# A change to a kernel

A Trainium2 kernel in raw Bass. Each change is traced through the code before it is run; then its result is given, and at the end why.

## The inputs

From the reference program:

~~~python
kernel_name = 'mk_conv_attn_hybrid_d4_conv_nchw512_r4_017889'
~~~

The reference program's inputs, by name, type and shape:

~~~text
x: float32 [8, 128, 16, 16]
L0_conv_Wq: float32 [16, 128]
L0_conv_bq: float32 [16]
L0_conv_Wk: float32 [16, 128]
L0_conv_bk: float32 [16]
L0_conv_Wv: float32 [128, 128]
L0_conv_bv: float32 [128]
L0_conv_gamma: float32 [1]
L0_conv_Wf: float32 [128, 128]
L0_conv_bn_w: float32 [128]
L0_conv_bn_b: float32 [128]
L0_conv_bn_mean: float32 [128]
L0_conv_bn_var: float32 [128]
L1_conv_Wq: float32 [64, 128]
L1_conv_bq: float32 [64]
L1_conv_Wk: float32 [64, 128]
L1_conv_bk: float32 [64]
L1_conv_Wv: float32 [128, 128]
L1_conv_bv: float32 [128]
L1_conv_Ws: float32 [16, 128]
L1_conv_bs: float32 [16]
L1_conv_We: float32 [16, 128]
L1_conv_be: float32 [16]
L2_attn_Wq: float32 [128, 128]
L2_attn_bq: float32 [128]
L2_attn_Wk: float32 [128, 128]
L2_attn_bk: float32 [128]
L2_attn_Wv: float32 [128, 128]
L2_attn_bv: float32 [128]
L2_attn_Wo: float32 [128, 128]
L2_attn_bo: float32 [128]
L2_ffn_gate_w: float32 [128, 8]
L2_ffn_gate_b: float32 [8]
L2_ffn_w1: float32 [8, 128, 512]
L2_ffn_b1: float32 [8, 512]
L2_ffn_w2: float32 [8, 512, 128]
L2_ffn_b2: float32 [8, 128]
L3_attn_Wq: float32 [128, 128]
L3_attn_Wkv: float32 [128, 256]
L3_attn_Wo: float32 [128, 128]
L3_attn_bo: float32 [128]
L3_ffn_router_w: float32 [128, 8]
L3_ffn_w1: float32 [8, 128, 256]
L3_ffn_w2: float32 [8, 256, 128]
L3_ffn_w3: float32 [8, 128, 256]
~~~

## The kernel

This version passes the check below. Parts that the changes do not touch are left out, as marked.

~~~python
from contextlib import ExitStack
import numpy as np
import concourse.bass as bass
from concourse import mybir
F32 = mybir.dt.float32
F32R = mybir.dt.float32r
BF16 = mybir.dt.bfloat16
ALU = mybir.AluOpType
ACT = mybir.ActivationFunctionType
AX = mybir.AxisListType
P = 128
B = 8
N = 256
S = N // P
T = B * N
H, DH = 8, 16
KD = 16
QK1 = 64
E = 8
TOPK = 2
F2 = 512
F3 = 256
CH = 512
NCH = T // CH
BLK = B * P
FREE_W = 2
FREE_ACC = 2
FREE_H = 3
FREE_Y = NCH + 1
BN_EPS = 1e-5
LN_EPS = 1e-5
PACK = [
# ... lines 33 to 40 left out
AT = {}
# ... lines 42 to 45 left out
NPACK = _at
class Chain:
    def __init__(self, engine, sem):
        self.engine, self.sem, self.base, self.n, self.total = engine, sem, None, 0, 0
    def done(self, ins):
        ins.then_inc(self.sem, 1)
        self.n += 1
        return ins
    def wait(self):
        if self.base is None:
            self.engine.wait_ge(self.sem, self.total + self.n)
        else:
            self.engine.wait_ge(self.sem, self.base + self.n)
    def loop(self, i, per):
        self.total += self.n
        self.base, self.n, self.per = i * per + self.total, 0, per
# ... lines 62 to 65 left out
def build(nc, a, out):
    ctx = ExitStack()
    with ctx:
        def sb(name, shape, dt=F32):
            return ctx.enter_context(nc.sbuf_tensor(name, shape, dt))
        def sem(name):
            return ctx.enter_context(nc.semaphore(name))
        ps = ctx.enter_context(nc.psum_tensor("ps", [P, 8, CH], F32))
        def psb(bank):
            return ps[:, bank, :].bitcast(BF16)
        w = sb("w", [P, NPACK])
        def wc(name, lo=0, hi=None, rows=P):
            x, y = AT[name]
            return w[0:rows, x + lo:(y if hi is None else x + hi)]
# ... lines 80 to 88 left out
        lnT = sb("lnT", [P, S, BLK])
        xH = sb("xH", [P, T], F32R)
        xL = sb("xL", [P, T], F32R)
        acc = sb("acc", [P, T])
        gd = nc.dram_tensor("gates_scratch", [2, E, T], F32, kind="Internal").ap()
        wb2 = sb("wb2", [P, B, 2 * P])
        bb2 = sb("bb2", [P, B, 3 * P])
        room = ExitStack()
        def own(name, shape, dt=F32):
            return room.enter_context(nc.sbuf_tensor(name, shape, dt))
# ... lines 99 to 127 left out
        chv, chp = Chain(None, dve_s), Chain(None, pool_s)
# ... lines 129 to 137 left out
        def _(sp):
            early = AT["bias1"][1]
            sp.dma_start(w[:, 0:early], a["pack"][:, 0:early]).then_inc(s_w, 16)
            def images_in(p, i):
                sp.dma_start(xs[:, p, :].rearrange("c (b n) -> c b n", b=2),
                             a["x"][bass.ds(2 * i, 2)].rearrange("b c n -> c b n")).then_inc(m[f"xs{p}"], 16)
            images_in(0, 0)
            images_in(1, 1)
            sp.dma_start(w[:, early:], a["pack"][:, early:]).then_inc(s_w2, 16)
            for p in range(2):
                sp.wait_ge(m["fp"], p + 1)
                images_in(p, 2 + p)
        @block.gpsimd
        def _(pool):
            chp.engine = pool
            chp.done(pool.memset(halfs[:], -0.5))
            pool.wait_ge(s_w, 16)
            chp.done(pool.tensor_scalar(bn_s[:], wc("bn_var"), BN_EPS, None, ALU.add))
            chp.wait()
            chp.done(pool.tensor_tensor(bn_inv[:], bn_s[:], halfs[:, 0:1], ALU.pow))
            chp.wait()
            pool.tensor_tensor(bn_s[:], wc("bn_w"), bn_inv[:], ALU.mult).then_inc(s_set_p, 1)
            pool.wait_ge(s_w2, 16)
            for dst, plain, swapped in ((wb2, "Wqkv2", "Wqk2r"), (bb2, "bqkv2", "bqk2r")):
                for i, (c_, s_) in enumerate((("cosq", "sinq"), ("cosk", "sink"))):
                    def heads(name):
                        return wc(name, i * P, (i + 1) * P).rearrange("p (h d) -> p h d", h=H)[:, None].to_broadcast([P, B, H, DH])
                    def angle(name):
                        return wc(name).rearrange("p (b d) -> p b d", b=B)[:, :, None].to_broadcast([P, B, H, DH])
                    o = dst[:, :, i * P:(i + 1) * P].rearrange("p b (h d) -> p b h d", h=H)
                    turned = rtmp[:].rearrange("p b (h d) -> p b h d", h=H)
                    chp.done(pool.tensor_tensor(o, heads(plain), angle(c_), ALU.mult))
                    chp.done(pool.tensor_tensor(turned, heads(swapped), angle(s_), ALU.mult))
                    chp.wait()
                    chp.done(pool.tensor_tensor(o, o, turned, ALU.add))
                    chp.wait()
            chp.done(pool.tensor_copy(bb2[:, :, 2 * P:], wc("bqkv2", 2 * P, 3 * P)[:, None].to_broadcast([P, B, P])))
            chp.wait()
            pool.memset(acc[:], 0.0).then_inc(s_rot, 1)
# ... lines 177 to 246 left out
        def _(act):
            act.wait_ge(s_set_v, 3)
            act.preload_act_table(ACT.Exp)
            def values(p, i):
                act.wait_ge(m["vtp"], i + 1)
                act.activation(vT0[:, p], bank(p, 2).rearrange("p (a b) -> p a b", a=4), ACT.Copy).then_inc(m["vt0"], 1)
            def exponentials(p, i):
                act.wait_ge(m["nm"], i + 1)
                for c in range(4):
                    act.activation(A0[:, p, c, :], bank(p, c // 2)[:, (c % 2) * N:(c % 2 + 1) * N], ACT.Exp,
                                   bias=nm0[:, p, c:c + 1], accum_out=sm0[:, p, c:c + 1]).then_inc(m["ex"], 1)
            def copy(p, i):
                act.wait_ge(m["atp"], 2 * i + 1)
                act.activation(AT0[:, p, 0:2, :], bank(p, 2).rearrange("p (a b) -> p a b", a=2), ACT.Copy).then_inc(m["at0a"], 1)
            def norm_relu(p, i):
                act.wait_ge(m["fp"], i + 1)
                act.activation(x1[:, p, :], bank(p, 0), ACT.Relu, bias=bn_t[:], scale=bn_s[:]).then_inc(m["x1"], 1)
            def keys1(p, i):
                act.wait_ge(m["kep"], i + 1)
                act.activation(ke1[:, p, :], bank(p, 0)[0:KD], ACT.Identity, bias=wc("be1", rows=KD)).then_inc(m["ke"], 1)
            def gate_exp(p, i):
                act.wait_ge(m["z"], i + 1)
                act.activation(g1[:, p, :], g1[:, p, :], ACT.Exp, scale=-1.0 / QK1).then_inc(m["ez"], 1)
            def exponentials1(p, i):
                act.wait_ge(m["nm1"], i + 1)
                for b in range(2):
                    act.activation(a1[:, p, b, :], bank(p, 1)[:, b * KD:(b + 1) * KD], ACT.Exp, bias=nm1[:, p, b:b + 1],
                                   accum_out=sm1[:, p, b:b + 1]).then_inc(m["ex1"], 1)
            with act.Fori(0, 2) as j:
                in_step((values, exponentials, copy, norm_relu, gate_exp, keys1, exponentials1), j)
# ... lines 277 to 295 left out
            def normalise(p, i):
                dve.wait_ge(m["ex"], 4 * i + 4)
                chv.done(dve.reciprocal(sm0[:, p, :], sm0[:, p, :]))
                chv.wait()
                dve.tensor_tensor(A0[:, p], A0[:, p], sm0[:, p, :, None].to_broadcast([P, 4, N]), ALU.mult).then_inc(m["an"], 1)
# ... lines 301 to 357 left out
        def ln_variance(dve, ch, s):
            ch.wait()
            dve.tensor_scalar(var[:, s, :], mv[:, s, :, 1], LN_EPS, None, ALU.add).then_inc(ln["var"], 1)
        def ln_pool(pool, n, s):
            pool.wait_ge(ln["var"], S * n + s + 1)
            pool.tensor_tensor(rstd[:, s, :], var[:, s, :], halfs[:], ALU.pow).then_inc(ln["rst"], 1)
        def ln_apply(dve, n, s):
            dve.wait_ge(ln["rst"], S * n + s + 1)
            for b in range(B):
                k = dve.tensor_scalar(xc[:, s, b, :], t[:, s, b, :], mv[:, s, b, 0:1], rstd[:, s, b:b + 1], ALU.subtract, ALU.mult)
            k.then_inc(ln["nrm"], 1)
        def add_bias(pool, n, name, done):
            for s in range(S):
                pool.wait_ge(ln["nrm"], S * n + s + 1)
                ts = t[:, s]
                pool.tensor_tensor(ts, ts, wc(name)[:, None].to_broadcast([P, B, P]), ALU.add).then_inc(done, 1)
        def flat(banks):
            return banks.rearrange("p a b -> p (a b)")
# ... lines 376 to 387 left out
        POOLS, PES = (1, 3, 4, 6, 7), (0, 2, 5)
# ... lines 389 to 398 left out
        def _(pool):
            for s in range(S):
                ln_pool(pool, 0, s)
            used = []
            for s in range(S):
                for which, (product, ready, count) in enumerate(((multiplied, "qkv", 2), (weighted, "pn", 1))):
                    pool.wait_ge(m2[ready], count * (s + 1))
                    for q in POOLS:
                        if len(used) >= 2:
                            pool.wait_ge(m2["red"], red_after(*used[-2]))
                        product(pool, s, q, prp[:, len(used) % 2]).then_inc(m2["pp"], 1)
                        used.append((s, which, q))
                    if s == 0 and which == 0:
                        add_bias(pool, 0, "bo2", m2["tbo"])
            ln_pool(pool, 1, 0)
        @block2.scalar
        def _(act):
            act.preload_act_table(ACT.Exp)
            ln_copies(act, 0, m2["ltp"], m2["lt"])
            for s in range(S):
                act.wait_ge(m2["ep"], s + 1)
                act.activation(sc2[:, s], sc2[:, s], ACT.Exp).then_inc(m2["e"], 1)
                act.wait_ge(m2["otp"], s + 1)
                act.activation(oT2[:, s, :], flat(ps[:, OTB2[s]:OTB2[s] + 2, :]), ACT.Copy).then_inc(m2["ot"], 1)
        @block2.tensor
        def _(pe):
            for s in range(S):
                ln_transposes(pe, 0, m2["ltp"], s)
            pe.wait_ge(s_rot, 1)
            for s in range(S):
                for g in range(2):
                    if s == 0:
                        pe.wait_ge(m2["lt"], 2 if g else 1)
                    else:
                        pe.wait_ge(m2["qkv"], g + 1)
                    for b in range(4):
                        i = 4 * g + b
                        lhsT, o = lnT[:, s, i * P:(i + 1) * P], ps[:, 4 * (1 - g) + b, :]
                        pe.matmul(o[:, 0:2 * P], lhsT, wb2[:, i, :], start=True, stop=True)
                        x = pe.matmul(o[:, 2 * P:3 * P], lhsT, wc("Wqkv2", 2 * P, 3 * P), start=True, stop=True)
                    x.then_inc(m2["qp"], 1)
            pe.wait_ge(m2["qkv"], 4)
            for s in range(S):
                for i, q in enumerate(PES):
                    pe.wait_ge(m2["pd"], len(PES) * s + i + 1)
                    o = ps[:, OTB2[s] + q // 4, (q % 4) * P:(q % 4 + 1) * P]
                    for k in range(B):
                        x = pe.matmul(o, prd[:, i % 2, k, :], ident, start=k == 0, stop=k == B - 1)
                    x.then_inc(m2["pred"], 1)
                pe.wait_ge(m2["red"], red_after(s, 1, B - 1))
                for q in range(B):
                    if q not in PES:
                        x = pe.transpose(ps[:, OTB2[s] + q // 4, (q % 4) * P:(q % 4 + 1) * P], o2[:, s, q, :], ident)
                x.then_inc(m2["otp"], 1)
                pe.wait_ge(m2["ot"], s + 1)
                for b in range(B):
                    x = pe.matmul(ps[:, FB2[s] + b // 4, (b % 4) * P:(b % 4 + 1) * P], oT2[:, s, b * P:(b + 1) * P], wc("Wo2"),
                                  start=True, stop=True)
                x.then_inc(m2["op"], 1)
        @block2.vector
        def _(dve):
# ... lines 460 to 492 left out
            def centre(s):
                dve.wait_ge(m2["red"], red_after(s, 0, B - 1))
                sc = sc2[:, s]
                chv.done(dve.tensor_reduce(mx2[:, s], sc.rearrange("p q k h -> p q h k"), AX.X, ALU.max))
                chv.wait()
                dve.tensor_tensor(sc, sc, mx2[:, s][:, :, None].to_broadcast([P, B, B, H]), ALU.subtract).then_inc(m2["ep"], 1)
            def normalise(s):
                dve.wait_ge(m2["e"], s + 1)
                chv.done(dve.tensor_reduce(mx2[:, s], sc2[:, s].rearrange("p q k h -> p q h k"), AX.X, ALU.add))
                chv.wait()
                chv.done(dve.reciprocal(mx2[:, s], mx2[:, s]))
                chv.wait()
                dve.tensor_tensor(sc2[:, s], sc2[:, s], mx2[:, s][:, :, None].to_broadcast([P, B, B, H]), ALU.mult).then_inc(m2["pn"], 1)
                dve.wait_ge(m2["pn"], s + 1)
            def add(s):
                dve.wait_ge(m2["op"], s + 1)
                dve.wait_ge(m2["tbo"], s + 1)
                ts = t[:, s]
                dve.tensor_tensor(ts, ts, ps[:, FB2[s]:FB2[s] + 2, :].rearrange("p a (b c) -> p (a b) c", c=P), ALU.add).then_inc(m2["done"], 1)
# ... lines 512 to 533 left out
            ln_apply(dve, 1, 0)
            add(1)
        gs = {n: sem("gate_" + n) for n in "ltp lt xl lgp ep e g gp gT st".split()}
        def gate_feature_major(xT, s):
            return xT[:].rearrange("p (b s n) -> p b s n", b=B, s=S)[:, :, s, :]
        def experts(layer, w_in, n_up, hid, gate_w, gate_b):
            hc = hid // P
# ... lines 541 to 543 left out
            R = S * B
# ... lines 545 to 553 left out
            G = own(f"G_{layer}", [P, 2, T])
# ... lines 555 to 558 left out
            def rounds(engine):
                for k in range(2 * NCH):
                    yield 0, k, False
                with engine.Fori(1, E // 2 - 1) as j:
                    for k in range(2 * NCH):
                        yield j, k, False
                for k in range(2 * NCH):
                    yield E // 2 - 1, k, True
# ... lines 567 to 572 left out
            def _(sp):
                def weights(j, p):
                    sp.wait_ge(z["split"], 2 * j + p + 1)
                    sp.dma_start(wraw[:, p, :], w_in[bass.ds(2 * j + p, 1)].rearrange("e p n -> p (e n)")).then_inc(zw[p][0], 16)
                def gates(j, p):
                    e = 2 * j + p
                    sp.wait_ge(z["yg"], NCH * e + 1)
                    for a_half in range(2):
                        c = slice(a_half * T // 2, (a_half + 1) * T // 2)
                        sp.dma_start(G[:, p, c], gd[layer][bass.ds(e, 1), c].to_broadcast([P, T // 2])).then_inc(zw[p][1 + a_half], 16)
                weights(0, 0)
                weights(0, 1)
                for s in range(S):
                    sp.wait_ge(gs["gT"], S * layer + s + 1)
                    sp.dma_start(gd[layer].rearrange("e (b s n) -> e b s n", b=B, s=S)[:, :, s, :],
                                 gT[:, s, :].rearrange("e (b n) -> e b n", b=B)).then_inc(gs["st"], 16)
                sp.wait_ge(gs["st"], 16 * S * (layer + 1))
                gates(0, 0)
                gates(0, 1)
                with sp.Fori(1, E // 2) as j:
                    for p in range(2):
                        weights(j, p)
                        gates(j, p)
                if layer == 1:
                    for c in range(NCH):
                        sp.wait_ge(z["acc"], (E - 1) * NCH + c + 1 + FREE_ACC)
                        sp.dma_start(out.rearrange("b c n -> c b n")[:, 2 * c:2 * c + 2, :],
                                     acc[:, c * CH:(c + 1) * CH].rearrange("c (b n) -> c b n", b=2)).then_inc(fin["st"], 16)
                    sp.wait_ge(fin["st"], 16 * NCH)
            @blk.gpsimd
            def _(pool):
                pool.sem_inc(z["split"], FREE_W)
                chp.engine = pool
                chp.done(pool.memset(cmp[:], 0.0))
                for s in range(S):
                    if layer == 1 or s == 1:
                        ln_pool(pool, nn, s)
                pool.sem_inc(z["acc"], FREE_ACC)
                def lower(j, p):
                    pool.wait_ge(z["wH"], 2 * j + p + 1)
                    pool.tensor_tensor(wL[:, p, 0:wcols], wraw[:, p, 0:wcols], wH[:, p, 0:wcols].bitcast(F32), ALU.subtract).then_inc(z["split"], 1)
                lower(0, 0)
                if layer == 1:
                    pool.wait_ge(fin["done"], NCH)
                for j, k, last in rounds(pool):
                    if k == 1:
                        lower(j, 1)
                    if k == NCH + 1 and not last:
                        lower(j + 1, 0)
                    c = k % NCH
                    pool.wait_ge(z["yg"], 2 * NCH * j + k + 1 + FREE_Y)
                    pool.tensor_tensor(acc[:, c * CH:(c + 1) * CH], acc[:, c * CH:(c + 1) * CH], yg[:, k % 2, :], ALU.add).then_inc(z["acc"], 1)
            @blk.scalar
            def _(act):
                act.preload_act_table(ACT.Exp)
                if layer == 1:
                    for c in range(NCH):
                        act.wait_ge(fin["tp"], c + 1)
                        act.activation(acc[:, c * CH:(c + 1) * CH], ps[:, 4 + c, :], ACT.Copy).then_inc(fin["done"], 1)
                for s in range(S):
                    act.wait_ge(gs["ltp"], S * layer + s + 1)
                    act.activation(lnT[:, s, :], flat(ps[:, 2 * s:2 * s + 2, :]), ACT.Copy).then_inc(gs["lt"], 1)
                act.wait_ge(gs["ep"], layer + 1)
                act.activation(pg[:], lg[:], ACT.Exp).then_inc(gs["e"], 1)
                act.preload_act_table(ACT.Gelu if layer == 0 else ACT.Silu)
                for j, k, last in rounds(act):
                    item = 2 * NCH * j + k
                    act.wait_ge(z["hl"], 2 * (item - 1) + FREE_H)
                    for h in range(hc):
                        act.wait_ge(z["hp"], item * hc + h + 1)
                        if layer == 0:
                            act.activation(hraw[:, k % 2, h, :], ps[:, h, :], ACT.Gelu,
                                           bias=bias[:, k // NCH, h:h + 1]).then_inc(z["act"], 1)
                        else:
                            act.activation(hraw[:, k % 2, h, :], ps[:, 2 * h, :], ACT.Silu).then_inc(z["act"], 1)
                    if layer == 1:
                        act.wait_ge(z["yp"], item - 1 + FREE_Y)
                        for h in range(hc):
                            act.wait_ge(z["hm"], item * hc + h + 1)
                            act.activation(hH[:, k % 2, h, :], hraw[:, k % 2, h, :], ACT.Copy).then_inc(z["hH"], 1)
                    if isinstance(j, int) and item == 0:
                        for s in range(S):
                            act.wait_ge(gs["gp"], S * layer + s + 1)
                            act.activation(gT[:, s, :].rearrange("p (a b) -> p a b", a=2), ps[0:E, 4 + 2 * s:6 + 2 * s, :], ACT.Copy).then_inc(gs["gT"], 1)
            @blk.tensor
            def _(pe):
                if layer == 1:
                    for c in range(NCH):
                        for i in range(4):
                            x = pe.transpose(ps[:, 4 + c, i * P:(i + 1) * P], t[:, i % 2, 2 * c + i // 2, :], ident)
                        x.then_inc(fin["tp"], 1)
                LGB = 6
                for s in range(S):
# ... lines 666 to 730 left out
            def _(dve):
                chv.engine = dve
                half = hc // 2
                def upper(j, p):
                    dve.wait_ge(zw[p][0], 16 * (j + 1))
                    if not isinstance(j, int) or j > 0:
                        dve.wait_ge(z["yp"], NCH * (2 * j + p - 1) + FREE_Y)
                    if layer == 0:
                        dve.tensor_copy(bias[:, p, :], wraw[:, p, wcols:])
                    dve.tensor_copy(wH[:, p, 0:wcols], wraw[:, p, 0:wcols]).then_inc(z["wH"], 1)
# ... lines 741 to 754 left out
                    dve.tensor_tensor(gate_feature_major(xL, s), lnv, gate_feature_major(xH, s).bitcast(F32), ALU.subtract).then_inc(gs["xl"], 1)
# ... lines 756 to 797 left out
                    dve.tensor_tensor(tc, tc, ps[:, 6 + c % 2, :].rearrange("p (b s c) -> p b s c", b=2, s=2), ALU.add).then_inc(fin["done"], 1)
# ... lines 799 to 818 left out
                for j, k, last in rounds(dve):
                    item = 2 * NCH * j + k
                    if layer == 1:
                        for h in range(hc):
                            dve.wait_ge(z["act"], item * hc + h + 1)
                            dve.tensor_tensor(hraw[:, k % 2, h, :], hraw[:, k % 2, h, :], ps[:, 2 * h + 1, :], ALU.mult).then_inc(z["hm"], 1)
                    if layer == 1:
                        gated_before(j, k)
                    for g in range(2):
# ... lines 828 to 833 left out
                        dve.wait_ge(z["hH"], 2 * item + g + 1)
                        dve.tensor_tensor(hL[:, k % 2, g * half:(g + 1) * half, :], src, hi.bitcast(F32), ALU.subtract).then_inc(z["hl"], 1)
                    if layer == 0:
                        gated_before(j, k)
# ... lines 838 to 850 left out
                        ln_variance(dve, chv, s)
        experts(0, a["ex2"], 1, F2, "gate2", "gateb2")
        room.close()
        wq3H, wq3L = own("wq3H", [P, 2 * P], F32R), own("wq3L", [P, 2 * P], F32R)
        wk3H, wk3L = own("wk3H", [P, 2 * P], F32R), own("wk3L", [P, 2 * P], F32R)
        wv3H, wv3L = own("wv3H", [P, P], F32R), own("wv3L", [P, P], F32R)
        wo3 = own("wo3", [P, 3, P], BF16)
        wtmp = own("wtmp", [P, P])
        q3H, q3L = own("q3H", [P, 2, N], F32R), own("q3L", [P, 2, N], F32R)
        k3H, k3S = own("k3H", [P, 2, N], F32R), own("k3S", [P, 2, N], F32R)
        v3r = own("v3r", [P, 2, S, P])
        vp3 = own("vp3", [P, B, S, H, 3, DH], BF16)
        mx3 = own("mx3", [P, H // 2, 2 * S])
        sm3 = own("sm3", [P, H // 2, 2 * S])
        smb3 = own("smb3", [P, H // 2, 2 * S], BF16)
        s3 = own("s3", [P, 2, 2 * S, N], BF16)
        p3 = own("p3", [P, 2, 2 * S, N], BF16)
        pT3 = own("pT3", [P, 2, 2, S, N], BF16)
        o3b = own("o3b", [P, S, P], BF16)
        oT3 = own("oT3", [P, N], BF16)
        m3 = {n: sem("at3_" + n) for n in
              "wh wl wr wo ltp lt xl vp vb vr v2 v prj pru prl sp sb sub ex p tp pt op o otp ot fp done tbo".split()}
        block4 = room.enter_context(nc.Block())
        QKB, TB, SB, OB = 0, 1, 2, 6
        def images(engine, step, around=None):
            for g in range(4):
                step(0, g, True)
            with engine.Fori(1, B - 2) as b:
                if around:
                    around(b)
                for g in range(4):
                    step(b, g, False)
            if around:
                around(None)
            for b in (B - 2, B - 1):
                for g in range(4):
                    step(b, g, False)
        def there(b, g):
            return not isinstance(b, int) or b < B
        def fragment(b, g, n):
            return b + (g + n) // 4, (g + n) % 4 // 2, (g + n) % 2
        def ahead(b, g, n):
            return (b, g + n) if g + n < 4 else (b + 1, g + n - 4)
        def by_head(x):
            return x.rearrange("p s (h d) -> p s h d", h=H)
        @block4.gpsimd
        def _(pool):
            for s in range(S):
                ln_pool(pool, 2, s)
            for i, (name, wh, wl) in enumerate((("Wq3", wq3H, wq3L), ("Wk3", wk3H, wk3L), ("Wv3", wv3H, wv3L))):
                pool.wait_ge(m3["wh"], i + 1)
                pool.tensor_tensor(wl[:], wc(name), wh[:].bitcast(F32), ALU.subtract).then_inc(m3["wl"], 1)
            pool.wait_ge(m3["wh"], 4)
            pool.tensor_tensor(wtmp[:], wc("Wo3"), wo3[:, 0], ALU.subtract).then_inc(m3["wr"], 1)
            pool.wait_ge(m3["wr"], 1)
            pool.wait_ge(m3["wh"], 5)
            pool.tensor_tensor(wo3[:, 2], wtmp[:], wo3[:, 1], ALU.subtract).then_inc(m3["wo"], 1)
            add_bias(pool, 2, "bo3", m3["tbo"])
            for b in range(B):
                pool.wait_ge(m3["v2"], b + 1)
                pool.tensor_tensor(vp3[:, b, :, :, 2, :], by_head(v3r[:, b % 2]), vp3[:, b, :, :, 1, :], ALU.subtract).then_inc(m3["v"], 1)
        @block4.scalar
        def _(act):
            act.preload_act_table(ACT.Exp)
            for name, wh in (("Wq3", wq3H[:]), ("Wk3", wk3H[:]), ("Wv3", wv3H[:]), ("Wo3", wo3[:, 0])):
                act.activation(wh, wc(name), ACT.Copy).then_inc(m3["wh"], 1)
            ln_copies(act, 2, m3["ltp"], m3["lt"])
            act.wait_ge(m3["wr"], 1)
            act.activation(wo3[:, 1], wtmp[:], ACT.Copy).then_inc(m3["wh"], 1)
            def upper(b, g, part, bank=QKB):
                act.wait_ge(m3["prj"], 4 * b + 2 * g + part + 1)
                dst, scale = ((q3H, DH ** -0.5), (k3H, 1.0))[part]
                act.activation(dst[:, g, :], ps[:, bank, part * N:(part + 1) * N], ACT.Copy, scale=scale).then_inc(m3["pru"], 1)
            def rounded(b, g):
                i = 4 * b + g
                act.wait_ge(m3["sp"], i + 1)
                if not (isinstance(b, int) and i < 2):
                    act.wait_ge(m3["ex"], 4 * (i - 1))
                act.activation(s3[:, g % 2], ps[:, SB + 2 * (g % 2):SB + 2 * (g % 2) + 2, :].rearrange("p a (s n) -> p (a s) n", s=2), ACT.Copy).then_inc(m3["sb"], 1)
            def exponentials(b, g):
                i = 4 * b + g
                act.wait_ge(m3["sub"], 4 * i + 4)
                if not (isinstance(b, int) and i < 2):
                    act.wait_ge(m3["tp"], i - 1)
                for r in range(4):
                    act.activation(p3[:, g % 2, r, :], s3[:, g % 2, r, :], ACT.Exp, accum_out=sm3[:, g, r:r + 1]).then_inc(m3["ex"], 1)
            def evacuate(b, g):
                i = 4 * b + g
                act.wait_ge(m3["tp"], i + 1)
                if not (isinstance(b, int) and i < 2):
                    act.wait_ge(m3["op"], i - 1)
                act.activation(pT3[:, g % 2].rearrange("p h k n -> p (h k n)"), psb(TB), ACT.Copy).then_inc(m3["pt"], 1)
            for n in range(4):
                upper(*fragment(0, 0, n), bank=n)
            for b in range(B):
                act.wait_ge(m3["vp"], b + 1)
                act.activation(vp3[:, b, :, :, 0, :], by_head(ps[:, 4 + b % 4, 0:N].rearrange("p (s c) -> p s c", s=S)),
                               ACT.Copy).then_inc(m3["vb"], 1)
            rounded(0, 0)
            rounded(0, 1)
            upper(*fragment(0, 0, 4))
            exponentials(0, 0)
            def step(b, g, first):
                if there(*ahead(b, g, 2)):
                    rounded(*ahead(b, g, 2))
                if not (first and g == 0):
                    evacuate(*((b, g - 1) if g else (b - 1, 3)))
                if there(*fragment(b, g, 5)[:2]):
                    upper(*fragment(b, g, 5))
                if there(*ahead(b, g, 1)):
                    exponentials(*ahead(b, g, 1))
            images(act, step)
            evacuate(B - 1, 3)
        @block4.tensor
        def _(pe):
            for s in range(S):
                ln_transposes(pe, 2, m3["ltp"], s)
            pe.wait_ge(m3["wl"], 3)
            pe.wait_ge(m3["wo"], 1)
            pe.wait_ge(m3["xl"], S)
            def project(b, g, part, bank=QKB):
                n = 4 * b + 2 * g + part
                if not (isinstance(b, int) and n < 4):
                    pe.wait_ge(m3["prl"], n)
                xa, xb = xH[:, bass.ds(b * N, N)], xL[:, bass.ds(b * N, N)]
                wh, wl = ((wq3H, wq3L), (wk3H, wk3L))[part]
                o, c = ps[:, bank, part * N:(part + 1) * N], slice(g * P, (g + 1) * P)
                pe.matmul(o, wh[:, c], xa, start=True, stop=False)
                pe.matmul(o, wh[:, c], xb, start=False, stop=False)
                pe.matmul(o, wl[:, c], xa, start=False, stop=True).then_inc(m3["prj"], 1)
            def scores(b, g):
                i = 4 * b + g
                if g % 2 == 0:
                    pe.wait_ge(m3["prl"], 4 * b + g + 2)
                if not (isinstance(b, int) and i < 2):
                    pe.wait_ge(m3["sb"], i - 1)
                for h in (2 * g, 2 * g + 1):
                    r, q = 32 * (h % 4), h // 4
                    for s in range(S):
                        o = ps[:, SB + 2 * (g % 2) + h % 2, s * N:(s + 1) * N]
                        pe.matmul(o, q3H[r:r + 32, q, s * P:(s + 1) * P], k3S[r:r + 32, q, :], start=True, stop=False)
                        x = pe.matmul(o, q3L[r:r + 32, q, s * P:(s + 1) * P], k3S[r:r + 32, q, :], start=False, stop=True)
                x.then_inc(m3["sp"], 1)
            def transposed(b, g):
                i = 4 * b + g
                pe.wait_ge(m3["p"], 4 * i + 4)
                if not (isinstance(b, int) and i == 0):
                    pe.wait_ge(m3["pt"], i)
                if g in (1, 2) and not (isinstance(b, int) and b == 0):
                    pe.wait_ge(m3["ot" if g == 1 else "done"], b)
                for h in range(2):
                    for kt in range(S):
                        for s in range(S):
                            x = pe.transpose(psb(TB)[:, ((h * S + kt) * S + s) * P:((h * S + kt) * S + s + 1) * P],
                                             p3[:, g % 2, h * S + s, kt * P:(kt + 1) * P], identb[:])
                x.then_inc(m3["tp"], 1)
            def values(b, g):
                i = 4 * b + g
                pe.wait_ge(m3["pt"], i + 1)
                if g == 0 and not (isinstance(b, int) and b == 0):
                    pe.wait_ge(m3["o"], b)
                for h in (2 * g, 2 * g + 1):
# ... lines 1013 to 1018 left out
            def out_transposed(b):
                pe.wait_ge(m3["o"], b + 1)
                for s in range(S):
                    x = pe.transpose(psb(TB)[:, s * P:(s + 1) * P], o3b[:, s, :], identb[:])
                x.then_inc(m3["otp"], 1)
            def final(b):
                pe.wait_ge(m3["ot"], b + 1)
                for s in range(S):
                    for i in range(3):
                        x = pe.matmul(ps[:, TB, s * P:(s + 1) * P], oT3[:, s * P:(s + 1) * P], wo3[:, i, :], start=i == 0, stop=i == 2)
                x.then_inc(m3["fp"], 1)
            for n in range(4):
                project(*fragment(0, 0, n), bank=n)
            for b in range(B):
                if b >= 4:
                    pe.wait_ge(m3["vr"], b - 3)
                for s in range(S):
                    o, c = ps[:, 4 + b % 4, s * P:(s + 1) * P], slice(b * N + s * P, b * N + (s + 1) * P)
                    pe.matmul(o, xH[:, c], wv3H[:], start=True, stop=False)
                    pe.matmul(o, xL[:, c], wv3H[:], start=False, stop=False)
                    x = pe.matmul(o, xH[:, c], wv3L[:], start=False, stop=True)
                x.then_inc(m3["vp"], 1)
            pe.wait_ge(m3["prl"], 4)
            scores(0, 0)
            pe.wait_ge(m3["vr"], B)
            scores(0, 1)
            project(*fragment(0, 0, 4))
            scores(0, 2)
            project(*fragment(0, 0, 5))
            pe.wait_ge(m3["v"], B)
            def step(b, g, first):
                if there(*ahead(b, g, 3)):
                    scores(*ahead(b, g, 3))
                if not (first and g == 0):
                    values(*((b, g - 1) if g else (b - 1, 3)))
                if g == 1 and not first:
                    out_transposed(b - 1)
                if g == 2 and not first:
                    final(b - 1)
                transposed(b, g)
                if there(*fragment(b, g, 6)[:2]):
                    project(*fragment(b, g, 6))
# ... lines 1061 to 1065 left out
        def _(dve):
            chv.engine = dve
            for s in range(S):
                ln_apply(dve, 2, s)
            for s in range(S):
                dve.wait_ge(m3["lt"], s + 1)
                lnv = lnT[:, s, :].rearrange("p (b n) -> p b n", b=B)
                chv.done(dve.tensor_copy(gate_feature_major(xH, s), lnv))
                chv.wait()
                dve.tensor_tensor(gate_feature_major(xL, s), lnv, gate_feature_major(xH, s).bitcast(F32), ALU.subtract).then_inc(m3["xl"], 1)
            def lower(b, g, part, bank=QKB):
                dve.wait_ge(m3["pru"], 4 * b + 2 * g + part + 1)
                src = ps[:, bank, part * N:(part + 1) * N]
                if part == 0:
                    x = dve.scalar_tensor_tensor(q3L[:, g, :], src, DH ** -0.5, q3H[:, g, :].bitcast(F32), ALU.mult, ALU.subtract)
                else:
                    x = dve.scalar_tensor_tensor(k3S[:, g, :], k3H[:, g, :].bitcast(F32), wc("kmask"), src, ALU.mult, ALU.add)
                x.then_inc(m3["prl"], 1)
            def centre(b, g):
                dve.wait_ge(m3["sb"], 4 * b + g + 1)
                chv.done(dve.tensor_reduce(mx3[:, g, :], s3[:, g % 2], AX.X, ALU.max))
                chv.wait()
                for r in range(4):
                    dve.tensor_scalar(s3[:, g % 2, r, :], s3[:, g % 2, r, :], mx3[:, g, r:r + 1], None, ALU.subtract).then_inc(m3["sub"], 1)
            def normalise(b, g):
                dve.wait_ge(m3["ex"], 4 * (4 * b + g) + 4)
                chv.done(dve.tensor_copy(smb3[:, g, :], sm3[:, g, :]))
                chv.wait()
                chv.done(dve.reciprocal(sm3[:, g, :], smb3[:, g, :]))
                chv.wait()
                for r in range(4):
                    dve.tensor_scalar(p3[:, g % 2, r, :], p3[:, g % 2, r, :], sm3[:, g, r:r + 1], None, ALU.mult).then_inc(m3["p"], 1)
            def gather(b):
                dve.wait_ge(m3["op"], 4 * b + 4)
                if not isinstance(b, int) or b > 0:
                    dve.wait_ge(m3["otp"], b)
                with nc.allow_low_precision(reason="the reference's output here is bfloat16; the sum itself is float32"):
                    dve.tensor_reduce(by_head(o3b[:]), ps[:, OB:OB + 2, 0:384].rearrange("p s (h a d) -> p s h d a", h=H, a=3),
                                      AX.X, ALU.add).then_inc(m3["o"], 1)
            def copy_out(b):
                dve.wait_ge(m3["otp"], b + 1)
                if not isinstance(b, int) or b > 0:
                    dve.wait_ge(m3["fp"], b)
                dve.tensor_copy(oT3[:], psb(TB)[:, 0:N]).then_inc(m3["ot"], 1)
            def add(b):
                dve.wait_ge(m3["fp"], b + 1)
                tb = t[:, :, bass.ds(b, 1), :].rearrange("p s b c -> p s (b c)")
                dve.tensor_tensor(tb, tb, ps[:, TB, 0:N].rearrange("p (s c) -> p s c", s=S), ALU.add).then_inc(m3["done"], 1)
            def split_values(b):
                dve.wait_ge(m3["vb"], b + 1)
                if b >= 2:
                    dve.wait_ge(m3["v"], b - 1)
                dve.tensor_tensor(by_head(v3r[:, b % 2]), by_head(ps[:, 4 + b % 4, 0:N].rearrange("p (s c) -> p s c", s=S)),
                                  vp3[:, b, :, :, 0, :], ALU.subtract).then_inc(m3["vr"], 1)
                dve.wait_ge(m3["vr"], b + 1)
                dve.tensor_copy(vp3[:, b, :, :, 1, :], by_head(v3r[:, b % 2])).then_inc(m3["v2"], 1)
            for n in range(4):
                lower(*fragment(0, 0, n), bank=n)
            for b in range(B):
                split_values(b)
            centre(0, 0)
            lower(*fragment(0, 0, 4))
            def step(b, g, first):
                if there(*ahead(b, g, 1)):
                    centre(*ahead(b, g, 1))
                normalise(b, g)
                if there(*fragment(b, g, 5)[:2]):
                    lower(*fragment(b, g, 5))
                if g == 0 and not first:
                    gather(b - 1)
                if g == 1 and not first:
                    copy_out(b - 1)
                if g == 2 and not first:
                    add(b - 1)
            def count(b):
                if b is None:
                    chv.end(B - 3)
                else:
                    chv.loop(b - 1, 12)
            dve.wait_ge(m3["tbo"], S)
            images(dve, step, count)
            gather(B - 1)
            copy_out(B - 1)
            add(B - 1)
        experts(1, a["ex3"], 2, F3, "router3", None)
        room.close()
def _layout(inp):
    def rows(v):
        return np.tile(np.asarray(v).reshape(1, -1), (P, 1))
# ... lines 1155 to 1160 left out
    def slots(x):
        return np.repeat(x.reshape(P, H, 1, DH), 2, axis=2).reshape(P, 2 * H * DH)
# ... lines 1163 to 1191 left out
def kernel(**inputs):
# ... lines 1193 to 1196 left out
    args = {k: nc.dram_tensor(f"in_{k}", v.shape, mybir.dt.from_np(v.dtype), kind="ExternalInput").ap() for k, v in arrays.items()}
    out = nc.dram_tensor("out", (B, P, N), F32, kind="ExternalOutput").ap()
# ... lines 1199 to 1202 left out
~~~

## The check

Each version is built for the chip and then run in the instruction-level simulator with its race detector on. The run must end, and the outputs must be finite and agree with the reference within bounds. A version can fail by a data race, a semaphore race, a deadlock, NaN or inf, wrong values, a read of memory that it has not written, or a refusal by the build. The simulator fills memory that was never written with NaN and refuses most reads of bytes that still belong to an earlier tile.

## Change 1, to the kernel above

~~~diff
--- before.py
+++ after.py
@@ -91,6 +91,11 @@
         xL = sb("xL", [P, T], F32R)
         acc = sb("acc", [P, T])
         gd = nc.dram_tensor("gates_scratch", [2, E, T], F32, kind="Internal").ap()
+        wq3H, wq3L = sb("wq3H", [P, 2 * P], F32R), sb("wq3L", [P, 2 * P], F32R)
+        wk3H, wk3L = sb("wk3H", [P, 2 * P], F32R), sb("wk3L", [P, 2 * P], F32R)
+        wv3H, wv3L = sb("wv3H", [P, P], F32R), sb("wv3L", [P, P], F32R)
+        wo3 = sb("wo3", [P, 3, P], BF16)
+        wtmp = sb("wtmp", [P, P])
         wb2 = sb("wb2", [P, B, 2 * P])
         bb2 = sb("bb2", [P, B, 3 * P])
         room = ExitStack()
@@ -534,6 +539,7 @@
             ln_apply(dve, 1, 0)
             add(1)
         gs = {n: sem("gate_" + n) for n in "ltp lt xl lgp ep e g gp gT st".split()}
+        w3 = {n: sem("w3_" + n) for n in "h l r o".split()}
         def gate_feature_major(xT, s):
             return xT[:].rearrange("p (b s n) -> p b s n", b=B, s=S)[:, :, s, :]
         def experts(layer, w_in, n_up, hid, gate_w, gate_b):
@@ -612,6 +618,15 @@
                     pool.wait_ge(z["wH"], 2 * j + p + 1)
                     pool.tensor_tensor(wL[:, p, 0:wcols], wraw[:, p, 0:wcols], wH[:, p, 0:wcols].bitcast(F32), ALU.subtract).then_inc(z["split"], 1)
                 lower(0, 0)
+                if layer == 0:
+                    for i, (name, wh, wl) in enumerate((("Wq3", wq3H, wq3L), ("Wk3", wk3H, wk3L), ("Wv3", wv3H, wv3L))):
+                        pool.wait_ge(w3["h"], i + 1)
+                        pool.tensor_tensor(wl[:], wc(name), wh[:].bitcast(F32), ALU.subtract).then_inc(w3["l"], 1)
+                    pool.wait_ge(w3["h"], 4)
+                    pool.tensor_tensor(wtmp[:], wc("Wo3"), wo3[:, 0], ALU.subtract).then_inc(w3["r"], 1)
+                    pool.wait_ge(w3["r"], 1)
+                    pool.wait_ge(w3["h"], 5)
+                    pool.tensor_tensor(wo3[:, 2], wtmp[:], wo3[:, 1], ALU.subtract).then_inc(w3["o"], 1)
                 if layer == 1:
                     pool.wait_ge(fin["done"], NCH)
                 for j, k, last in rounds(pool):
@@ -625,6 +640,9 @@
             @blk.scalar
             def _(act):
                 act.preload_act_table(ACT.Exp)
+                if layer == 0:
+                    for name, wh in (("Wq3", wq3H[:]), ("Wk3", wk3H[:]), ("Wv3", wv3H[:]), ("Wo3", wo3[:, 0])):
+                        act.activation(wh, wc(name), ACT.Copy).then_inc(w3["h"], 1)
                 if layer == 1:
                     for c in range(NCH):
                         act.wait_ge(fin["tp"], c + 1)
@@ -634,6 +652,9 @@
                     act.activation(lnT[:, s, :], flat(ps[:, 2 * s:2 * s + 2, :]), ACT.Copy).then_inc(gs["lt"], 1)
                 act.wait_ge(gs["ep"], layer + 1)
                 act.activation(pg[:], lg[:], ACT.Exp).then_inc(gs["e"], 1)
+                if layer == 0:
+                    act.wait_ge(w3["r"], 1)
+                    act.activation(wo3[:, 1], wtmp[:], ACT.Copy).then_inc(w3["h"], 1)
                 act.preload_act_table(ACT.Gelu if layer == 0 else ACT.Silu)
                 for j, k, last in rounds(act):
                     item = 2 * NCH * j + k
@@ -851,13 +872,9 @@
                         ln_variance(dve, chv, s)
         experts(0, a["ex2"], 1, F2, "gate2", "gateb2")
         room.close()
-        wq3H, wq3L = own("wq3H", [P, 2 * P], F32R), own("wq3L", [P, 2 * P], F32R)
-        wk3H, wk3L = own("wk3H", [P, 2 * P], F32R), own("wk3L", [P, 2 * P], F32R)
-        wv3H, wv3L = own("wv3H", [P, P], F32R), own("wv3L", [P, P], F32R)
-        wo3 = own("wo3", [P, 3, P], BF16)
-        wtmp = own("wtmp", [P, P])
         q3H, q3L = own("q3H", [P, 2, N], F32R), own("q3L", [P, 2, N], F32R)
         k3H, k3S = own("k3H", [P, 2, N], F32R), own("k3S", [P, 2, N], F32R)
+        v3f = own("v3f", [P, B, S, P])
         v3r = own("v3r", [P, 2, S, P])
         vp3 = own("vp3", [P, B, S, H, 3, DH], BF16)
         mx3 = own("mx3", [P, H // 2, 2 * S])
@@ -869,7 +886,7 @@
         o3b = own("o3b", [P, S, P], BF16)
         oT3 = own("oT3", [P, N], BF16)
         m3 = {n: sem("at3_" + n) for n in
-              "wh wl wr wo ltp lt xl vp vb vr v2 v prj pru prl sp sb sub ex p tp pt op o otp ot fp done tbo".split()}
+              "ltp xh xl vp vf v0 vr v prj pru prl sp sb sub ex sbr rc p tp pta ptv op o otp ot fp done tbo".split()}
         block4 = room.enter_context(nc.Block())
         QKB, TB, SB, OB = 0, 1, 2, 6
         def images(engine, step, around=None):
@@ -897,26 +914,38 @@
         def _(pool):
             for s in range(S):
                 ln_pool(pool, 2, s)
-            for i, (name, wh, wl) in enumerate((("Wq3", wq3H, wq3L), ("Wk3", wk3H, wk3L), ("Wv3", wv3H, wv3L))):
-                pool.wait_ge(m3["wh"], i + 1)
-                pool.tensor_tensor(wl[:], wc(name), wh[:].bitcast(F32), ALU.subtract).then_inc(m3["wl"], 1)
-            pool.wait_ge(m3["wh"], 4)
-            pool.tensor_tensor(wtmp[:], wc("Wo3"), wo3[:, 0], ALU.subtract).then_inc(m3["wr"], 1)
-            pool.wait_ge(m3["wr"], 1)
-            pool.wait_ge(m3["wh"], 5)
-            pool.tensor_tensor(wo3[:, 2], wtmp[:], wo3[:, 1], ALU.subtract).then_inc(m3["wo"], 1)
-            add_bias(pool, 2, "bo3", m3["tbo"])
-            for b in range(B):
-                pool.wait_ge(m3["v2"], b + 1)
-                pool.tensor_tensor(vp3[:, b, :, :, 2, :], by_head(v3r[:, b % 2]), vp3[:, b, :, :, 1, :], ALU.subtract).then_inc(m3["v"], 1)
+            def split_values(b):
+                if b >= 2:
+                    pool.wait_ge(m3["v"], b - 1)
+                if b % 4 == 0:
+                    pool.wait_ge(m3["vf"], b // 4 + 1)
+                v, r = by_head(v3f[:, b]), by_head(v3r[:, b % 2])
+                pool.tensor_copy(vp3[:, b, :, :, 0, :], v).then_inc(m3["v0"], 1)
+                pool.wait_ge(m3["v0"], 2 * b + 1)
+                pool.tensor_tensor(r, v, vp3[:, b, :, :, 0, :], ALU.subtract).then_inc(m3["vr"], 1)
+                pool.wait_ge(m3["vr"], b + 1)
+                pool.tensor_copy(vp3[:, b, :, :, 1, :], r).then_inc(m3["v0"], 1)
+                pool.wait_ge(m3["v0"], 2 * b + 2)
+                pool.tensor_tensor(vp3[:, b, :, :, 2, :], r, vp3[:, b, :, :, 1, :], ALU.subtract).then_inc(m3["v"], 1)
+            def normalise(i):
+                g = i % 4
+                pool.wait_ge(m3["rc"], i + 1)
+                for r in range(4):
+                    pool.tensor_scalar(p3[:, g % 2, r, :], p3[:, g % 2, r, :], sm3[:, g, r:r + 1], None, ALU.mult).then_inc(m3["p"], 1)
+            split_values(0)
+            for i in range(4 * B):
+                normalise(i)
+                if i == 0:
+                    add_bias(pool, 2, "bo3", m3["tbo"])
+                if i % 4 == 1 and i // 4 + 1 < B:
+                    split_values(i // 4 + 1)
         @block4.scalar
         def _(act):
             act.preload_act_table(ACT.Exp)
-            for name, wh in (("Wq3", wq3H[:]), ("Wk3", wk3H[:]), ("Wv3", wv3H[:]), ("Wo3", wo3[:, 0])):
-                act.activation(wh, wc(name), ACT.Copy).then_inc(m3["wh"], 1)
-            ln_copies(act, 2, m3["ltp"], m3["lt"])
-            act.wait_ge(m3["wr"], 1)
-            act.activation(wo3[:, 1], wtmp[:], ACT.Copy).then_inc(m3["wh"], 1)
+            for s in range(S):
+                act.wait_ge(m3["ltp"], s + 1)
+                act.activation(gate_feature_major(xH, s), flat(ps[:, 2 * s:2 * s + 2, :]).rearrange("p (b n) -> p b n", b=B),
+                               ACT.Copy).then_inc(m3["xh"], 1)
             def upper(b, g, part, bank=QKB):
                 act.wait_ge(m3["prj"], 4 * b + 2 * g + part + 1)
                 dst, scale = ((q3H, DH ** -0.5), (k3H, 1.0))[part]
@@ -939,13 +968,12 @@
                 act.wait_ge(m3["tp"], i + 1)
                 if not (isinstance(b, int) and i < 2):
                     act.wait_ge(m3["op"], i - 1)
-                act.activation(pT3[:, g % 2].rearrange("p h k n -> p (h k n)"), psb(TB), ACT.Copy).then_inc(m3["pt"], 1)
+                act.activation(pT3[:, g % 2, 0].rearrange("p k n -> p (k n)"), psb(TB)[:, 0:CH], ACT.Copy).then_inc(m3["pta"], 1)
             for n in range(4):
                 upper(*fragment(0, 0, n), bank=n)
-            for b in range(B):
-                act.wait_ge(m3["vp"], b + 1)
-                act.activation(vp3[:, b, :, :, 0, :], by_head(ps[:, 4 + b % 4, 0:N].rearrange("p (s c) -> p s c", s=S)),
-                               ACT.Copy).then_inc(m3["vb"], 1)
+            for q in range(2):
+                act.wait_ge(m3["vp"], 4 * q + 4)
+                act.activation(v3f[:, 4 * q:4 * q + 4].rearrange("p b s c -> p b (s c)"), ps[:, 4:8, 0:N], ACT.Copy).then_inc(m3["vf"], 1)
             rounded(0, 0)
             rounded(0, 1)
             upper(*fragment(0, 0, 4))
@@ -965,8 +993,8 @@
         def _(pe):
             for s in range(S):
                 ln_transposes(pe, 2, m3["ltp"], s)
-            pe.wait_ge(m3["wl"], 3)
-            pe.wait_ge(m3["wo"], 1)
+            pe.wait_ge(w3["l"], 3)
+            pe.wait_ge(w3["o"], 1)
             pe.wait_ge(m3["xl"], S)
             def project(b, g, part, bank=QKB):
                 n = 4 * b + 2 * g + part
@@ -995,7 +1023,8 @@
                 i = 4 * b + g
                 pe.wait_ge(m3["p"], 4 * i + 4)
                 if not (isinstance(b, int) and i == 0):
-                    pe.wait_ge(m3["pt"], i)
+                    pe.wait_ge(m3["pta"], i)
+                    pe.wait_ge(m3["ptv"], i)
                 if g in (1, 2) and not (isinstance(b, int) and b == 0):
                     pe.wait_ge(m3["ot" if g == 1 else "done"], b)
                 for h in range(2):
@@ -1006,7 +1035,10 @@
                 x.then_inc(m3["tp"], 1)
             def values(b, g):
                 i = 4 * b + g
-                pe.wait_ge(m3["pt"], i + 1)
+                if g == 0 and (not isinstance(b, int) or b + 1 <= B):
+                    pe.wait_ge(m3["v"], b + 1)
+                pe.wait_ge(m3["pta"], i + 1)
+                pe.wait_ge(m3["ptv"], i + 1)
                 if g == 0 and not (isinstance(b, int) and b == 0):
                     pe.wait_ge(m3["o"], b)
                 for h in (2 * g, 2 * g + 1):
@@ -1030,8 +1062,8 @@
             for n in range(4):
                 project(*fragment(0, 0, n), bank=n)
             for b in range(B):
-                if b >= 4:
-                    pe.wait_ge(m3["vr"], b - 3)
+                if b == 4:
+                    pe.wait_ge(m3["vf"], 1)
                 for s in range(S):
                     o, c = ps[:, 4 + b % 4, s * P:(s + 1) * P], slice(b * N + s * P, b * N + (s + 1) * P)
                     pe.matmul(o, xH[:, c], wv3H[:], start=True, stop=False)
@@ -1040,12 +1072,11 @@
                 x.then_inc(m3["vp"], 1)
             pe.wait_ge(m3["prl"], 4)
             scores(0, 0)
-            pe.wait_ge(m3["vr"], B)
+            pe.wait_ge(m3["vf"], 2)
             scores(0, 1)
             project(*fragment(0, 0, 4))
             scores(0, 2)
             project(*fragment(0, 0, 5))
-            pe.wait_ge(m3["v"], B)
             def step(b, g, first):
                 if there(*ahead(b, g, 3)):
                     scores(*ahead(b, g, 3))
@@ -1068,11 +1099,9 @@
             for s in range(S):
                 ln_apply(dve, 2, s)
             for s in range(S):
-                dve.wait_ge(m3["lt"], s + 1)
-                lnv = lnT[:, s, :].rearrange("p (b n) -> p b n", b=B)
-                chv.done(dve.tensor_copy(gate_feature_major(xH, s), lnv))
-                chv.wait()
-                dve.tensor_tensor(gate_feature_major(xL, s), lnv, gate_feature_major(xH, s).bitcast(F32), ALU.subtract).then_inc(m3["xl"], 1)
+                dve.wait_ge(m3["xh"], s + 1)
+                dve.tensor_tensor(gate_feature_major(xL, s), flat(ps[:, 2 * s:2 * s + 2, :]).rearrange("p (b n) -> p b n", b=B),
+                                  gate_feature_major(xH, s).bitcast(F32), ALU.subtract).then_inc(m3["xl"], 1)
             def lower(b, g, part, bank=QKB):
                 dve.wait_ge(m3["pru"], 4 * b + 2 * g + part + 1)
                 src = ps[:, bank, part * N:(part + 1) * N]
@@ -1087,14 +1116,18 @@
                 chv.wait()
                 for r in range(4):
                     dve.tensor_scalar(s3[:, g % 2, r, :], s3[:, g % 2, r, :], mx3[:, g, r:r + 1], None, ALU.subtract).then_inc(m3["sub"], 1)
-            def normalise(b, g):
-                dve.wait_ge(m3["ex"], 4 * (4 * b + g) + 4)
-                chv.done(dve.tensor_copy(smb3[:, g, :], sm3[:, g, :]))
-                chv.wait()
-                chv.done(dve.reciprocal(sm3[:, g, :], smb3[:, g, :]))
-                chv.wait()
-                for r in range(4):
-                    dve.tensor_scalar(p3[:, g % 2, r, :], p3[:, g % 2, r, :], sm3[:, g, r:r + 1], None, ALU.mult).then_inc(m3["p"], 1)
+            def inverse(b, g):
+                i = 4 * b + g
+                dve.wait_ge(m3["ex"], 4 * i + 4)
+                dve.tensor_copy(smb3[:, g, :], sm3[:, g, :]).then_inc(m3["sbr"], 1)
+                dve.wait_ge(m3["sbr"], i + 1)
+                dve.reciprocal(sm3[:, g, :], smb3[:, g, :]).then_inc(m3["rc"], 1)
+            def evacuate(b, g):
+                i = 4 * b + g
+                dve.wait_ge(m3["tp"], i + 1)
+                if not (isinstance(b, int) and i < 2):
+                    dve.wait_ge(m3["op"], i - 1)
+                dve.tensor_copy(pT3[:, g % 2, 1].rearrange("p k n -> p (k n)"), psb(TB)[:, CH:2 * CH]).then_inc(m3["ptv"], 1)
             def gather(b):
                 dve.wait_ge(m3["op"], 4 * b + 4)
                 if not isinstance(b, int) or b > 0:
@@ -1108,27 +1141,20 @@
                     dve.wait_ge(m3["fp"], b)
                 dve.tensor_copy(oT3[:], psb(TB)[:, 0:N]).then_inc(m3["ot"], 1)
             def add(b):
+                dve.wait_ge(m3["tbo"], S)
                 dve.wait_ge(m3["fp"], b + 1)
                 tb = t[:, :, bass.ds(b, 1), :].rearrange("p s b c -> p s (b c)")
                 dve.tensor_tensor(tb, tb, ps[:, TB, 0:N].rearrange("p (s c) -> p s c", s=S), ALU.add).then_inc(m3["done"], 1)
-            def split_values(b):
-                dve.wait_ge(m3["vb"], b + 1)
-                if b >= 2:
-                    dve.wait_ge(m3["v"], b - 1)
-                dve.tensor_tensor(by_head(v3r[:, b % 2]), by_head(ps[:, 4 + b % 4, 0:N].rearrange("p (s c) -> p s c", s=S)),
-                                  vp3[:, b, :, :, 0, :], ALU.subtract).then_inc(m3["vr"], 1)
-                dve.wait_ge(m3["vr"], b + 1)
-                dve.tensor_copy(vp3[:, b, :, :, 1, :], by_head(v3r[:, b % 2])).then_inc(m3["v2"], 1)
             for n in range(4):
                 lower(*fragment(0, 0, n), bank=n)
-            for b in range(B):
-                split_values(b)
             centre(0, 0)
             lower(*fragment(0, 0, 4))
             def step(b, g, first):
                 if there(*ahead(b, g, 1)):
                     centre(*ahead(b, g, 1))
-                normalise(b, g)
+                inverse(b, g)
+                if not (first and g == 0):
+                    evacuate(*((b, g - 1) if g else (b - 1, 3)))
                 if there(*fragment(b, g, 5)[:2]):
                     lower(*fragment(b, g, 5))
                 if g == 0 and not first:
@@ -1141,9 +1167,9 @@
                 if b is None:
                     chv.end(B - 3)
                 else:
-                    chv.loop(b - 1, 12)
-            dve.wait_ge(m3["tbo"], S)
+                    chv.loop(b - 1, 4)
             images(dve, step, count)
+            evacuate(B - 1, 3)
             gather(B - 1)
             copy_out(B - 1)
             add(B - 1)
~~~

### Trace

1. The hunks in order:
- The six Wq3/Wk3/Wv3 parts, `wo3` and `wtmp` move from `room` to the outer stack.
- Semaphores `w3` h, l, r, o are added.
- The expert block of layer 0 gets the weight splits on Pool and ACT.
- `v3f` (8192 B per partition) is added, and the names in `m3` change.
- Pool in block4 takes `split_values` and `normalise`.
- ACT writes `xH` straight from banks 0-3.
- ACT's `evacuate` copies half of bank 1, and V goes to `v3f` in two copies.
- PE waits use `w3`, `pta`/`ptv`, `v` and `vf`.
- DVE takes `xL` from PSUM, `inverse`, and `evacuate` of the other half of bank 1. `tbo` moves into `add`, and `chv.loop` goes from 12 to 4.

2. Space and semaphores. The moved weights are 4·1024 + 2·512 + 768 + 512 = 6400 B, now live beside the rooms of block2 and layer 0. Hidden allocations keep the totals from being formed. `m3` goes from 29 names to 28 and `w3` adds 4, a net growth of 3. Nothing printed shows a limit crossed.

3. Weight splits.
- ACT's four copies raise `w3["h"]` to 4. Pool follows with `h` >= 1, 2, 3, 4 and raises `r`. ACT waits for `r` >= 1 and writes `wo3[:, 1]`, making `h` = 5. Pool then writes `wo3[:, 2]`.
- Can this hang? ACT now waits for `r` before its rounds, and Pool reaches `r` only after `lower(0, 0)`, which needs `wH` >= 1. The DVE call of `upper(0, 0)` is not printed. The first `hp` needs `wH`, and ACT's rounds wait for `hp`, so the passing program cannot have put that call behind ACT's rounds.
- Pool then waits for `h` >= 5, which needs `ep`. Pool's `ln_pool`, `FREE_ACC` and `lower(0, 0)` have already been issued, and later Pool work serves only the rounds. No cycle appears.
- PE's `w3["l"]` >= 3 and `w3["o"]` >= 1 in block4 are met in the earlier block.

4. `xH` and `xL`. ACT waits for `ltp` s+1, reads banks 2s and 2s+1, and raises `xh`. DVE waits for `xh` s+1, then reads the same banks, so the two engines are ordered there. DVE has one PSUM input and one SBUF input, which is legal. PE waits for `xl` >= 2 before `project` overwrites banks 0-3. `ln_transposes` is left out; the `flat(ps[:, 2 * s:2 * s + 2, :])` form matches the expert block.

5. V. PE fills banks 4-7 for b = 0..3. ACT waits for `vp` 4 and copies four banks. PE at b = 4 waits for `vf` 1, and ACT's second copy waits for `vp` 8. `pe.wait_ge(m3["vf"], 2)` stands before `scores(0, 1)` in banks 4 and 5.
- On Pool, b = 0 takes `v0` 1, `vr` 1, `v0` 2, `v` 1. At b = 4 it waits for `v` 3 and `vf` 2, then `v0` 9, `vr` 5, `v0` 10, `v` 5. Slot b % 2 of `v3r` is free by `v` >= b-1.
- The instructions stay on the same partitions of each core and have waits between them. PE at `values(b, 0)` waits for `v` b+1, so each `vp3[:, b]` is written before its first read. Pool touches no PSUM here.

6. Softmax. `inverse(i)` waits for `ex` 4i+4, copies to `smb3`, waits for `sbr` i+1, and the reciprocal raises `rc`. Pool waits for `rc` i+1 and raises `p` four times; PE waits for 4i+4. Reuse of `sm3[:, g]` at i+4 follows `tp` >= i+3, which follows `p` and `rc` of i. Reuse of `p3` slots waits for `tp` >= i-1. These close.

7. The chain. Only `centre` still uses `chv`: one increment per step, four per image. `chv.loop(b - 1, 4)` agrees, and `Fori(1, 6)` has five trips, matching `chv.end(B - 3)`. `end` is left out, as is its use of `per`.

8. Does the added DVE wait for `tp` make a cycle? At i = 1:
- DVE does `centre(2)`, `inverse(1)`, then `evacuate(0)`.
- PE's `transposed(0)` needs `p` 4 from Pool, fed by `inverse(0)`.
- PE then needs `pta` 1 and `ptv` 1 for `values(0)`, both posted without needing `transposed(1)`.

At a middle image b = 3, g = 1, DVE's `evacuate(3, 0)` precedes `copy_out(2)`. PE's `values(3, 0)` precedes `out_transposed(2)`, and `transposed(3, 1)` waits for `ot` 3. At g = 0, `evacuate(b-1, 3)` precedes `gather(b-1)`. At the end, `evacuate(B - 1, 3)` stands before `gather(B - 1)`. The cycle question closes with no loop found. Lines 1061-1065 of PE's tail are left out.

9. `add`. `dve.wait_ge(m3["tbo"], S)` now stands inside `add`, the only DVE write of `t` here. Pool's `add_bias` follows `normalise(0)` and needs only `nrm`. This closes.

10. The divided evacuation. `TB` is 1. `psb(TB)` has 1024 bf16 columns, exactly one 2 KiB bank. PE's column ((h·2+kt)·2+s)·128 puts h = 0 in 0-511 and h = 1 in 512-1023, so the data mapping into `pT3[:, g % 2, 0]` and `[..., 1]` is right.

ACT executes: `act.wait_ge(m3["tp"], i + 1)`, `op` >= i-1, then reads `psb(TB)[:, 0:CH]`. DVE executes: `dve.wait_ge(m3["tp"], i + 1)`, `op` >= i-1, then reads `psb(TB)[:, CH:2 * CH]`. Both are released by one PE increment.

11. Does any line order these two reads? ACT increments `pta` and DVE increments `ptv`; both are awaited only by PE. ACT's earlier work in the step is `rounded(i+2)` (step i+1 does `rounded(i+3)`), and DVE's is `centre` and `inverse`; none waits on the other's evacuation. For i = 0, both engines may sit at `tp` >= 1 together. A middle trip, i = 14, repeats it with `tp` >= 15, and i = 31 with `tp` >= 32. The accesses cover all 128 partitions, hence the same four quadrants of bank 1.

12. Do disjoint columns or two reads save it? The Trainium skill's page on PSUM says that ScalarE and VectorE on one bank and quadrant at the same time raise `PSUM_COLLISION`, reads against reads and disjoint columns included, with wrong data for the readers. So different bytes do not close it. Before the change ACT alone read all of bank 1 and PE waited on `pt`. The other shared banks are ordered, for example `xh` for banks 0-3 and `pru` before `lower` for bank 0.

13. Weighing. Semaphore counts, buffer reuse, numeric mapping and operand rules closed where printed. The one open place is bank 1: two engines released by the same `tp`, with nothing between them. Whether the detector counts a read against a read as a bank conflict is the remaining doubt. The forecast is a PSUM bank conflict between the ACT and DVE `evacuate`, first possible at i = 0.

Verdict before the run: it fails with a data race (chance of passing: 45 in 100).

### Result

The version failed with a data race.

~~~text
PsumBankConflict: PSUM bank conflict (core 0): Activation READ(ps) and the earlier DVE READ(ps) both use PSUM bank 1, partitions 0-31, and nothing orders them: the earlier instruction is DVE instruction #510 and engine Activation is only synchronized with DVE instructions through #501.
Prior Instruction I-4447 : DVE TensorCopy wait:S[at3_tp]>=1 out=[dt.bfloat16@pT3_set+512:[[2048, 128], [1, 512]]] in=[dt.bfloat16@ps_set+1536:[[8192, 128], [1, 512]]]  update:S[at3_ptv]++1
Current Instruction I-3289 : ACT Activation wait:S[at3_tp]>=1 out=[dt.bfloat16@pT3_set:[[2048, 128], [1, 512]]] in=[dt.bfloat16@ps_set+1024:[[8192, 128], [1, 512]], 0, 1, 0] func=ActivationFunctionType.Copy  update:S[at3_pta]++1
~~~

## Trying a fix

Steps 11 to 13 found this fault: DVE #510 and the ACT copy both wait only for at3_tp >= 1 and read bank 1. A repair that keeps both half copies as they are must order one read after the other; banks 0 to 7 are all in use, so DVE should wait for ACT's `pta`.

~~~diff
--- before.py
+++ after.py
@@ -1126,4 +1126,5 @@
                 i = 4 * b + g
                 dve.wait_ge(m3["tp"], i + 1)
+                dve.wait_ge(m3["pta"], i + 1)
                 if not (isinstance(b, int) and i < 2):
                     dve.wait_ge(m3["op"], i - 1)
~~~

DVE now reads its half after ACT's read completes, and ACT's next read follows `tp`, which follows `ptv` through PE. The next `pta` increment is therefore also ordered after the new wait. ACT reaches `evacuate(i-1)` through `rounded(i+2)`, whose `prl` need of i+4 is below the i+5 that DVE has supplied, so no cycle appears. The left-out PE tail and `Chain.end` may still hide a second fault. Chance of passing: 86 in 100.

The patched version passed the check.

The run confirms that waiting for `pta` i+1 cures the conflict and that no cycle or second fault shows in this check; not run on a chip. It gives up the overlap of the two half copies, since DVE now starts after ACT has finished, but keeps their division and the rest of the change. The weight, V and softmax parts passed together, not one by one. No other printed place needs the same wait.

## Why change 1 failed

The deciding rule is in the Trainium skill's PSUM page: two engines may not access one bank and quadrant at once, even when both only read and their columns are disjoint. Before the change ACT alone read bank 1 at this point, so its queue and `pt` sufficed. On a chip, reads that overlap in time would raise the collision error, and the page measures that colliding readers mostly get wrong data. This kernel on a chip: not run.

The trace in hindsight. The forecast was right. Steps 10 to 12 decided it.

The trace's numbers recount correctly, among them 6400 B, 28 names, `v0` 9 and 10, and 4 per image.

Step 3 rested on the unprinted call of `upper(0, 0)`, step 4 on `ln_transposes`, step 7 on `end`, and step 8 on the PE tail.

The result settles step 13's doubt: the checker does count read against read.

To carry over. When one PSUM evacuation is divided between ScalarE and VectorE, compute the bank and quadrants of each part. Where they share a bank and quadrant, look for waits, direct or through a third engine, that order the two accesses. Disjoint columns, or both being reads, do not replace that order; different banks or different quadrants need none.
